# A change to a kernel

A Trainium2 kernel in Tile. Each change is traced through the code before it is run; then its result is given, and at the end why.

## The inputs

From the reference program:

~~~python
kernel_name = 'mk_adj_seq_d1_adj_256_870abe'
def setup_inputs(seed: int = 0):
    np.random.seed(seed)
    _w = jnp.asarray
    def _rec_inputs():
        import jax
        import jax.numpy as jnp
        _gk = jax.random.key(seed)
        x = -9.806e-05 + 1 * jax.random.normal(jax.random.fold_in(_gk, 1), (16, 1024, 256), jnp.float32)
        _a = jax.random.bernoulli(jax.random.fold_in(_gk, 2), 0.00390625, (1024, 1024))
        _a = jnp.logical_or(_a, jnp.swapaxes(_a, -1, -2))
        _a = jnp.logical_or(_a, jnp.eye(1024, dtype=bool))
        _af = _a.astype(jnp.float32)
        _af = _af * jax.random.uniform(jax.random.fold_in(_gk, 3), (1024, 1024), jnp.float32, 0.05, 0.189921)
        adj = _af
        return x, adj
    x, adj = _rec_inputs()
    def _L0_gnn_setup():
        import jax, jax.numpy as jnp
        import numpy as np
        B, C, D = (16, 128, 256)
        key = jax.random.key(seed)
        ks = jax.random.split(key, 12)
        s = 0.05
        return {'h_t': jax.random.normal(ks[0], (B, C, D), jnp.float32), 'A_a': jax.random.normal(ks[1], (C, C), jnp.float32) * s, 'A_m': jax.random.normal(ks[2], (C, C), jnp.float32) * s, 'W1': jax.random.normal(ks[3], (2 * D, D), jnp.float32) * s, 'b1': jax.random.normal(ks[4], (D,), jnp.float32) * s, 'W2': jax.random.normal(ks[5], (D, 1), jnp.float32) * s, 'b2': jax.random.normal(ks[6], (1,), jnp.float32) * s, 'Wa': jax.random.normal(ks[7], (D, D), jnp.float32) * s, 'ba': jax.random.normal(ks[8], (D,), jnp.float32) * s, 'Wm': jax.random.normal(ks[9], (D, D), jnp.float32) * s, 'bm': jax.random.normal(ks[10], (D,), jnp.float32) * s, 'beta1': jnp.float32(1.0), 'beta2': jnp.float32(1.0), 'beta3': jnp.float32(1.0)}
    _L0_gnn_all = _L0_gnn_setup()
    _L0_gnn_in = {k: v for k, v in _L0_gnn_all.items() if k in ('W1', 'b1', 'W2', 'b2', 'Wa', 'ba', 'Wm', 'bm', 'beta1', 'beta2', 'beta3', )}
    del _L0_gnn_all
    return {
        "x": x,
        "adj": adj,
        "L0_gnn_W1": _L0_gnn_in["W1"],
        "L0_gnn_b1": _L0_gnn_in["b1"],
        "L0_gnn_W2": _L0_gnn_in["W2"],
        "L0_gnn_b2": _L0_gnn_in["b2"],
        "L0_gnn_Wa": _L0_gnn_in["Wa"],
        "L0_gnn_ba": _L0_gnn_in["ba"],
        "L0_gnn_Wm": _L0_gnn_in["Wm"],
        "L0_gnn_bm": _L0_gnn_in["bm"],
        "L0_gnn_beta1": _L0_gnn_in["beta1"],
        "L0_gnn_beta2": _L0_gnn_in["beta2"],
        "L0_gnn_beta3": _L0_gnn_in["beta3"],
    }
~~~

## The kernel

This version passes the check below.

~~~python
from contextlib import ExitStack
import concourse.bass as bass
import concourse.tile as tile
from concourse import bass_isa, mybir
from concourse._compat import with_exitstack
FP = mybir.dt.float32
FR = mybir.dt.float32r
I32 = mybir.dt.int32
AF = mybir.ActivationFunctionType
ALU = mybir.AluOpType
AX = mybir.AxisListType
P = 128
@with_exitstack
def kernel_body(
    ctx: ExitStack,
    tc: tile.TileContext,
    x: bass.AP,
    xT: bass.AP,
    adj: bass.AP,
    adjT: bass.AP,
    W1: bass.AP,
    b1: bass.AP,
    W2: bass.AP,
    b2: bass.AP,
    Wa: bass.AP,
    ba: bass.AP,
    Wm: bass.AP,
    bm: bass.AP,
    beta1: bass.AP,
    beta2: bass.AP,
    beta3: bass.AP,
    out: bass.AP,
):
    nc = tc.nc
    B, N, D = x.shape
    NT = N // P
    DC = D // P
    GB = 4
    NG = B // GB
    GD = GB * D
    W = 64
    NW = P // W
    TW = 5
    E = TW * P
    S = 24
    U = W // 2
    V = 16
    FROM = [0, 11, 24, 37, 48]
    NEW = [0] + [v + V for v in FROM[:-1]]
    RC = 5 + S
    BIG = float(N * N)
    assert D == 256 and DC == 2 and NW == 2 and S % 8 == 0 and FROM[-1] + V == W and len(FROM) == TW
    const = ctx.enter_context(tc.tile_pool(name="const", bufs=1))
    dram = ctx.enter_context(tc.tile_pool(name="dram", bufs=1, space=bass.MemoryType.DRAM))
    table = [dram.tile([N, 2 * GD], FP, name=f"table{g}") for g in range(NG)]
    adj_flat = adjT.rearrange("v (u one) -> (v u) one", one=1)
    x_rows = x.rearrange("b n d -> n b d")
    xT_rows = xT.rearrange("b (c p) n -> p (b c) n", p=P)
    def load_rows(src, n, name, engine=nc.scalar, at_=None):
        t = const.tile([P, n], FP, name=name) if at_ is None else at_
        engine.dma_start(t, bass.AP(tensor=src.tensor, offset=src.offset, ap=[[0, P], [1, n]]))
        return t
    def load_weights(src, name, engine=nc.scalar):
        t = const.tile([P, DC, D], FP, name=name)
        engine.dma_start(t, src.rearrange("(c p) k -> p c k", p=P))
        return t
    w_u = load_weights(W1[0:D], "w_u")
    def fixed(shape, name, dt=FP):
        return const.tile(shape, dt, name=name)
    ones = fixed([P, 2], "ones")
    nc.vector.memset(ones[:, 0:1], 1.0)
    nc.vector.memset(ones[:, 1:2], -1.0)
    nc.scalar.activation(fixed([P, 2], "gated"), ones, AF.Sigmoid)
    ukey = fixed([P, N], "ukey")
    nc.vector.tensor_tensor_scan(ukey, ones[:, 0:1].to_broadcast([P, N]), ones[:, 1:2].to_broadcast([P, N]),
                                 float(N + 1), ALU.mult, ALU.add)
    upto = fixed([P, E], "upto")
    nc.vector.tensor_scalar(upto, ukey[:, :E], -1.0, float(N), ALU.mult, ALU.add)
    rows32 = fixed([P, 32], "rows32")
    nc.vector.transpose(rows32, upto[:, :32])
    row = rows32[:, 0:1]
    for q in range(1, P // 32):
        sl = slice(32 * q, 32 * q + 32)
        nc.vector.tensor_scalar(row[sl], row[sl], float(32 * q), None, ALU.add)
    late = fixed([P, 1], "late")
    nc.vector.tensor_scalar(late, row, float(W), None, ALU.is_ge)
    soon = fixed([P, 1], "soon")
    nc.vector.tensor_scalar(soon, row, float(W), None, ALU.is_lt)
    inw = fixed([P, 1], "inw")
    nc.vector.scalar_tensor_tensor(inw, late, -float(W), row, ALU.mult, ALU.add)
    bounds = fixed([P, 2, TW], "bounds")
    for j in range(TW):
        nc.gpsimd.memset(bounds[:, 0, j:j + 1], float(NEW[j]))
        nc.gpsimd.memset(bounds[:, 1, j:j + 1], float(FROM[j]))
    reached = fixed([P, TW], "reached")
    nc.vector.tensor_scalar(reached, bounds[:, 0, :], inw, None, ALU.is_le)
    start_ = fixed([P, TW], "start_")
    nc.vector.tensor_scalar(start_, upto[:, :TW], float(P), BIG, ALU.mult, ALU.add)
    nc.vector.tensor_tensor(start_, start_, reached, ALU.mult)
    nc.vector.tensor_scalar(start_, start_, -BIG, None, ALU.add)
    until = fixed([P, 1], "until")
    nc.vector.tensor_scalar(bounds[:, 1, :], bounds[:, 1, :], inw, None, ALU.is_le, ALU.add, accum_out=until)
    nc.vector.tensor_scalar(until, until, float(P), None, ALU.mult)
    place = fixed([P, TW, V], "place")
    for j in range(TW):
        nc.gpsimd.tensor_copy(place[:, j, :], upto[:, FROM[j]:FROM[j] + V])
    ident = fixed([P, P], "ident")
    nc.vector.tensor_scalar(ident, upto[:, :P], row, None, ALU.is_equal)
    slot, nth = fixed([P, E], "slot"), upto[:, :S]
    for j in range(TW):
        for half in range(2):
            nc.gpsimd.tensor_copy(
                slot[:, j * P + half * W:j * P + half * W + W].rearrange("p (e f g) -> p e f g", e=2, f=8),
                upto[:, j * P:(j + 1) * P].rearrange("p (e g half f) -> p half e f g", e=2, g=4, half=2)[:, half ^ j % 2])
    spot = fixed([P, 2], "spot")
    before = fixed([P, P], "before")
    for j in range(2):
        nc.vector.scalar_tensor_tensor(before, slot[:, j * P:(j + 1) * P], float(-j * P), ident, ALU.add, ALU.mult,
                                       accum_out=spot[:, j:j + 1])
    nc.vector.tensor_scalar(before, upto[:, :P], row, None, ALU.is_gt)
    nc.vector.tensor_scalar(before[:, W:], before[:, W:], late, None, ALU.mult)
    slot_of = fixed([P, NW, TW], "slot_of")
    for j in range(2):
        nc.vector.tensor_scalar(slot_of[:, 0, j::2], upto[:, j:TW:2], float(P), spot[:, j:j + 1], ALU.mult, ALU.add)
    nc.vector.tensor_copy(slot_of[:, 1, :], slot_of[:, 0, :])
    unit = fixed([P, P], "unit", FR)
    nc.vector.tensor_scalar(unit, upto[:, :P], 0.0, None, ALU.is_ge)
    edge = fixed([P, 1], "edge")
    nc.vector.tensor_scalar(edge, inw, 0.0, None, ALU.is_equal)
    def spread(parts, v):
        nc.vector.tensor_copy(parts, v)
        nc.vector.tensor_tensor(parts[W:], v[W:], parts[W:].bitcast(FP), ALU.subtract)
        nc.vector.tensor_scalar(parts, parts.bitcast(FP), edge, None, ALU.mult)
    b1_p = fixed([P, D], "b1_p", FR)
    bias_p = fixed([P, D], "bias_p", FR)
    uidx = const.tile([P, NT * NW, TW], I32, name="uidx")
    vidx = const.tile([P, NT * NW, TW], I32, name="vidx")
    val = const.tile([P, NT * NW, TW], FP, name="val")
    onehot = const.tile([P, NT * NW, TW, V], mybir.dt.bfloat16, name="onehot")
    whose = const.tile([P, NT * NW, E], mybir.dt.uint8, name="whose")
    thr = const.tile([P, NT], FP, name="thr")
    rest = const.tile([P, NT], FP, name="rest")
    nc.gpsimd.memset(val, 0.0)
    turns = const.tile([P, NT + 1], I32, name="turns")
    main = ctx.enter_context(ExitStack())
    gat = main.enter_context(tc.tile_pool(name="gat", bufs=1))
    one = main.enter_context(tc.tile_pool(name="one", bufs=1))
    big = main.enter_context(tc.tile_pool(name="big", bufs=2))
    hts = main.enter_context(tc.tile_pool(name="hts", bufs=1))
    wk = main.enter_context(tc.tile_pool(name="wk", bufs=3))
    lst = ExitStack()
    lists_done = lst.close
    lst = lst.enter_context(tc.tile_pool(name="lst", bufs=1))
    psc = main.enter_context(tc.tile_pool(name="psc", bufs=2, space=bass.MemoryType.PSUM))
    psa = main.enter_context(tc.tile_pool(name="psa", bufs=1, space=bass.MemoryType.PSUM))
    psm = main.enter_context(tc.tile_pool(name="psm", bufs=3, space=bass.MemoryType.PSUM))
    def small(name):
        return psm.tile([P, 512], FP, name="misc")
    def aside(vt):
        return psc.tile([P, GD], FP, name="pc") if vt < EARLY - 1 else small("pl")
    NF = 8
    at_slot, free = {}, list(range(NF))
    EARLY = 4
    fetched = []
    for i in range(NF):
        fetched.append(gat.tile([P, 2 * GD], FP, name=f"fetched{i}"))
    for unset in (fetched[NF - 3][:, :GD], fetched[NF - 2], fetched[NF - 1][:, GD:]):
        nc.gpsimd.memset(unset, 0.0)
    def lists(vt):
        key = fetched[vt + 1][:, :N] if vt < EARLY else lst.tile([P, N], FP, name="key", bufs=1)
        (nc.sync if vt < EARLY else nc.gpsimd).dma_start(key, adjT[vt * P:(vt + 1) * P, :])
        yield "load"
        R = lst.tile([P, RC], FP, name="R", bufs=4)
        top = R[:, 5:5 + S]
        count = lst.tile([P, 1], FP, name="count", bufs=4)
        unread = whose[:, vt * NW:(vt + 1) * NW, :].rearrange("p w e -> p (w e)")[:, :N]
        for c in range(0, N, N if vt < EARLY else N // 2):
            c = slice(c, c + (N if vt < EARLY else N // 2))
            nc.vector.scalar_tensor_tensor(key[:, c], key[:, c], 0.0, ukey[:, c], ALU.not_equal, ALU.mult)
            yield "op"
        yield "slot"
        nc.scalar.activation(unread, key, AF.Sign, accum_out=count)
        yield "cut"
        cand = lst.tile([P, N // P, 8], FP, name="cand", bufs=2)
        for c in range(N // P):
            nc.vector.max(cand[:, c, :], key[:, c * P:(c + 1) * P])
            if c < N // P - 1:
                yield "op"
        yield "cut"
        cut = lst.tile([P, 1], FP, name="cut", bufs=2)
        nc.vector.tensor_reduce(cut, cand[:, :, 7], AX.X, ALU.max)
        yield "op"
        keys = cand.rearrange("p c e -> p (c e)")
        nc.vector.scalar_tensor_tensor(keys, keys, cut, keys, ALU.is_ge, ALU.mult)
        yield "op"
        for s in range(0, S, 8):
            nc.vector.max(top[:, s:s + 8], keys)
            yield "op"
            if s + 8 < S:
                nc.vector.scalar_tensor_tensor(keys, keys, top[:, s + 7:s + 8], keys, ALU.is_lt, ALU.mult)
                yield "op"
        used = lst.tile([P, S], FP, name="used", bufs=4)
        nc.vector.tensor_scalar(used, top, 0.0, None, ALU.is_gt, ALU.add, accum_out=R[:, 0:1])
        yield "op"
        nc.vector.tensor_scalar(R[:, 2:3], row, float(N), float(vt * P * N), ALU.mult, ALU.add)
        yield "op"
        nc.vector.memset(R[:, 3:4], 1.0)
        yield "op"
        nc.vector.tensor_copy(R[:, 4:5], inw)
        yield "op"
        ahead_ = lst.tile([P, TW], FP, name="ahead", bufs=4)
        nc.vector.tensor_scalar(ahead_, reached, R[:, 0:1], None, ALU.mult)
        yield "step"
        pw = aside(vt)
        nc.tensor.matmul(pw[:, :TW], before, ahead_, start=True, stop=True)
        yield "wait"
        first = R[:, 1:2]
        from_ = lst.tile([P, TW], FP, name="from", bufs=4)
        nc.vector.tensor_tensor(from_, pw[:, :TW], start_, ALU.add)
        yield "op"
        nc.vector.tensor_reduce(first, from_, AX.X, ALU.max)
        yield "op"
        held = lst.tile([P, 1], FP, name="held", bufs=4)
        nc.vector.tensor_scalar(held, first, -1.0, until, ALU.mult, ALU.add)
        yield "op"
        nc.vector.tensor_scalar(held, held, 0.0, R[:, 0:1], ALU.max, ALU.min)
        yield "op"
        nc.vector.tensor_tensor(R[:, 0:1], held, first, ALU.add)
        yield "op"
        nc.vector.tensor_tensor(rest[:, vt:vt + 1], count, held, ALU.subtract)
        yield "cut"
        mark = lst.tile([P, E], FP, name="made", bufs=1)
        nc.vector.tensor_scalar(mark, slot, R[:, 0:1], None, ALU.is_lt)
        yield "op"
        none = lst.tile([P, 1], FP, name="none", bufs=4)
        nc.vector.tensor_scalar(none, held, 0.0, float(N + 1), ALU.is_equal, ALU.mult)
        yield "op"
        nc.vector.tensor_scalar(held, held, -1.0, None, ALU.add)
        yield "op"
        nc.vector.scalar_tensor_tensor(mark, slot, first, mark, ALU.is_ge, ALU.mult)
        yield "op"
        last = lst.tile([P, 1], FP, name="last", bufs=4)
        nc.vector.scalar_tensor_tensor(used, nth, held, top, ALU.is_equal, ALU.mult, accum_out=last)
        yield "op"
        nc.vector.tensor_tensor(thr[:, vt:vt + 1], last, none, ALU.add)
        yield "op"
        RR = lst.tile([P, NW, RC], FP, name="RR", bufs=2)
        few = lst.tile([P, E], mybir.dt.uint8, name="few", bufs=2)
        yield "slot"
        for w, mine in enumerate((soon, late)):
            nc.vector.tensor_scalar(RR[:, w, :], R, mine, None, ALU.mult)
        yield "step"
        nc.gpsimd.tensor_copy(few, mark)
        for w in range(NW):
            for h in range(2):
                nc.gpsimd.dma_start(whose[h * W:(h + 1) * W, vt * NW + w, :], few[w * W:(w + 1) * W])
        pe = aside(vt)
        for j in range(TW):
            nc.tensor.matmul(pe[:, j * NW * RC:(j + 1) * NW * RC], mark[:, j * P:(j + 1) * P],
                             RR.rearrange("p w r -> p (w r)"), start=True, stop=True)
        M = NW * TW
        L = lst.tile([P, M, RC], FP, name="L", bufs=2)
        nc.scalar.copy(L.rearrange("p (w j) r -> p w j r", w=NW),
                       pe[:, :M * RC].rearrange("p (j w r) -> p w j r", w=NW, r=RC))
        yield "wait"
        s_of = lst.tile([P, M], FP, name="s_of", bufs=2)
        nc.vector.tensor_tensor(s_of, slot_of.rearrange("p w j -> p (w j)"), L[:, :, 1], ALU.subtract)
        yield "op"
        eq = lst.tile([P, M, S], FP, name="eq", bufs=1)
        nc.vector.tensor_tensor(eq, nth.unsqueeze(1).to_broadcast([P, M, S]),
                                s_of.unsqueeze(2).to_broadcast([P, M, S]), ALU.is_equal)
        yield "op"
        nc.vector.tensor_tensor(eq, eq, L[:, :, 5:], ALU.mult)
        yield "op"
        k_of = lst.tile([P, M], FP, name="k_of", bufs=2)
        nc.vector.tensor_reduce(k_of, eq, AX.X, ALU.add)
        yield "op"
        sl = slice(vt * NW, (vt + 1) * NW)
        nc.vector.tensor_scalar(uidx[:, sl].rearrange("p w j -> p (w j)"), k_of, -1.0, float(N), ALU.mult, ALU.add)
        yield "op"
        nc.vector.tensor_tensor(k_of, L[:, :, 2], k_of, ALU.subtract)
        yield "op"
        nc.vector.scalar_tensor_tensor(k_of, L[:, :, 3], -BIG, k_of, ALU.mult, ALU.add)
        yield "op"
        nc.vector.tensor_scalar(vidx[:, sl].rearrange("p w j -> p (w j)"), k_of, BIG + N, None, ALU.add)
        yield "op"
        wanted.extend((i, j) for i in range(vt * NW, (vt + 1) * NW) for j in range(TW))
        yield "cut"
        col = L.rearrange("p (w j) r -> p w j r", w=NW)
        nc.vector.tensor_tensor(
            onehot[:, sl], place.unsqueeze(1).to_broadcast([P, NW, TW, V]),
            col[:, :, :, 4:5].to_broadcast([P, NW, TW, V]), ALU.is_equal)
    wanted = []
    def fetch_val(n):
        for i, j in wanted[:n]:
            nc.gpsimd.indirect_dma_start(
                out=val[:, i, j:j + 1], out_offset=None, in_=adj_flat,
                in_offset=bass.IndirectOffsetOnAxis(ap=vidx[:, i, j:j + 1], axis=0),
                bounds_check=N * N - 1, oob_is_err=False)
        del wanted[:n]
    longest = const.tile([P, NT], FP, name="longest")
    def count_rest():
        most = const.tile([P, 1], FP, name="most")
        nc.vector.tensor_reduce(most, longest, AX.X, ALU.max)
        nc.vector.tensor_copy(turns[:, :NT], longest)
        nc.vector.tensor_copy(turns[:, NT:], most)
    due = {}
    def after(step, f):
        due.setdefault(step, []).append(f)
    FIRST = 6
    order = [(g, vt) for some in (range(FIRST), range(FIRST, NT)) for g in range(2) for vt in some]
    again = [(g, vt) for g in range(2) for vt in range(FIRST, NT)]
    order += [(g, vt) for g in range(2, NG) for vt in range(NT)]
    hTs = {}
    NH = NT + 2
    def hT_places(pool, n, first=0):
        return [pool.tile([P, GB, DC, P], FP, name=f"hT{first + i}") for i in range(n)]
    hT_free = hT_places(hts, NH)
    def drop_hT(k, step=None):
        t = hTs.pop(k)
        if step is None:
            hT_free.append(t)
        else:
            after(step, lambda: hT_free.append(t))
    def load_hT(k, engine=nc.sync):
        g, nt = k
        hTs[k] = hT_free.pop(0)
        engine.dma_start(hTs[k].rearrange("p b c n -> p (b c) n"),
                         xT_rows[:, g * GB * DC:(g + 1) * GB * DC, nt * P:(nt + 1) * P])
    def load_halves(k, step):
        g, nt = k
        t = hTs[k] = hT_free.pop(0)
        for i in range(2):
            sl = slice(i * W, (i + 1) * W)
            after(step + i, lambda sl=sl: nc.gpsimd.dma_start(
                t[sl].rearrange("p b c n -> p (b c) n"),
                xT_rows[sl, g * GB * DC:(g + 1) * GB * DC, nt * P:(nt + 1) * P]))
    def copy_h(k, engine=nc.scalar):
        g, nt = k
        engine.dma_start(table[g][nt * P:(nt + 1) * P, GD:].rearrange("n (b d) -> n b d", b=GB),
                            x_rows[nt * P:(nt + 1) * P, g * GB:(g + 1) * GB, :])
    def half_product(p, hT, wt, h, begun):
        for bb in range(2):
            for i in range(DC):
                nc.tensor.matmul(p[:, bb * D:(bb + 1) * D], hT[:, 2 * h + bb, i, :], wt[:, i, :],
                                 start=(i == 0 and not begun), stop=(i == DC - 1), skip_group_check=begun)
    def add_row(p, parts):
        nc.tensor.matmul(p, unit, parts.unsqueeze(1).to_broadcast([P, 2, D]),
                         start=True, stop=False, skip_group_check=True)
    behind = []
    def copied(step, t, p):
        if step >= ROOM and step % T in BEHIND:
            behind.append((t, p))
        else:
            nc.scalar.copy(t, p)
    def rows(k, tab=None):
        g, nt = k
        for h in range(2):
            step = yield
            c = slice(2 * h * D, (2 * h + 2) * D)
            p = small("p")
            half_product(p, hTs[k], w_u, h, False)
            t = big.tile([P, 2 * D], FP, name=f"tab{h}") if tab is None else tab[:, c]
            copied(step, t, p)
            if h == 1 and k in again:
                drop_hT(k, step + 1 if tab is None else None)
            if tab is None:
                after(step + 1, lambda t=t, c=c: nc.sync.dma_start(table[g][nt * P:(nt + 1) * P, c], t))
        if tab is not None:
            after(step + 1, lambda: nc.sync.dma_start(table[g][nt * P:(nt + 1) * P, :GD], tab))
    cuts = {}
    def halves(k):
        X = cuts[k] = [big.tile([P, GD], FR, name="X", bufs=3)]
        low = one.tile([P, GD], FP, name="low")
        for h in range(2):
            step = yield
            c = slice(2 * h * D, (2 * h + 2) * D)
            p = small("p")
            add_row(p, b1_p)
            half_product(p, hTs[order[k]], w_v, h, True)
            nc.scalar.copy(X[0][:, c], p)
            nc.scalar.copy(low[:, c], p)
        after(step + (2 if k else 1), lambda: nc.vector.tensor_tensor(low, low, X[0].bitcast(FP), ALU.subtract))
        step = yield
        X.append(big.tile([P, GD], FR, name="X", bufs=3))
        copied(step, X[1][W:], X[0][W:].bitcast(FP))
        for w in range(NW):
            step = yield
            copied(step, X[w][(1 - w) * W:(2 - w) * W], low[w * W:(w + 1) * W])
    engines = mybir.EngineType
    main.enter_context(tc.manual_schedule(
        engines={engines.PE, engines.DVE, engines.Activation, engines.Pool, engines.SP}))
    def do(step):
        for f in due.pop(step, ()):
            f()
    def go(gen, step):
        try:
            gen.send(step)
        except StopIteration:
            pass
    T = TW * NW
    BS = NG * NT
    EVS = 3
    ROOM, MORE, LISTS, AHEAD = 10, 3, 110, 14
    BEHIND = (5, 6, 7, 8)
    def where(n):
        k, s = divmod(n, T)
        w, j = divmod(s, TW)
        return k, *order[k], w, j
    def fetch(n):
        k, g, vt, w, j = where(n)
        at_slot[n] = free.pop(0)
        nc.gpsimd.indirect_dma_start(
            out=fetched[at_slot[n]], out_offset=None, in_=table[g],
            in_offset=bass.IndirectOffsetOnAxis(ap=uidx[:, vt * NW + w, j:j + 1], axis=0),
            bounds_check=N - 1, oob_is_err=False)
    def whole(pieces):
        return (said for said in pieces if said not in ("op", "slot"))
    made = [whole(lists(vt)) if vt < EARLY else lists(vt) for vt in range(NT)]
    turn = [(g, vt) for g in range(2) for vt in (*range(FIRST, NT), *range(FIRST))]
    tabs = [fetched[0][:, :GD], fetched[NF - 1][:, :GD], *(f[:, GD:] for f in fetched)]
    for i in range(NT):
        load_hT(turn[i])
        if i in (0, 1, 3, 5):
            next(made[(i + 1) // 2])
    w_v = load_weights(W1[D:2 * D], "w_v", nc.sync)
    spare_ = hT_free.pop(0)
    spare = spare_.rearrange("p b c n -> p b (c n)")
    b1_b = load_rows(b1, D, "b1_b", nc.sync, spare[:, 0])
    w2_b = load_rows(W2, D, "w2_b", nc.sync)
    b2_b = load_rows(b2, 1, "b2_b", nc.sync)
    COPIES = 2
    for i in range(COPIES):
        copy_h(turn[i], nc.sync)
    script = ("r r 0 0", "r r 1 0 0", "r r 1", "r 0 0", "r r 1", "0 2 r 1", "0 0 r r", "1 2 r 1", "v r r 2", "r 1 3",
              "h 2 1 1", "h 2 2 3 u", "2 f 2 2 w h h h", "k m 3 w 3 3 3")
    marks, pcs, accs, evs, hbs, LTs, lefts = {}, {}, {}, {}, {}, {}, {}
    def load_mark(q):
        marks[q] = big.tile([P, E], FR, name="mark")
        nc.scalar.copy(marks[q], whose[:, order[q // NW][1] * NW + q % NW, :])
    def warm(times):
        acc = psa.tile([P, 2, D], FP, name="acc")
        for i in range(times):
            nc.tensor.matmul(acc, unit, b1_p.unsqueeze(1).to_broadcast([P, 2, D]), start=True, stop=True)
    m = 0
    piece = None
    parts = halves(0)
    for t, turns_ in enumerate(script):
        step = t - 100
        do(step)
        for c in turns_.split():
            if c == "r":
                if m % 2 == 0:
                    piece = rows(turn[m // 2], tabs[m // 2] if m // 2 < len(tabs) else None)
                    next(piece)
                go(piece, step)
                if m % 2 == 0 and m // 2 + COPIES < NT:
                    copy_h(turn[m // 2 + COPIES], nc.sync)
                m += 1
            elif c == "h":
                go(parts, step)
            elif c == "v":
                fetch_val(T)
                spread(b1_p, b1_b)
                next(parts)
            elif c == "f":
                for n in range(NF):
                    fetch(n)
                    if n == 2:
                        load_hT(turn[NT + 1], nc.gpsimd)
                        w_a = load_weights(Wa, "w_a", nc.gpsimd)
                        w_m = load_weights(Wm, "w_m", nc.gpsimd)
                    elif n == 5:
                        next(made[EARLY])
            elif c == "k":
                load_hT(turn[NT])
            elif c == "u":
                fetch_val(3)
            elif c == "m":
                load_mark(0)
            elif c == "w":
                warm(6)
            else:
                next(made[int(c)], None)
    do(len(script) - 100)
    def scale_late():
        nc.vector.tensor_scalar(ba_b, ba_b, be2, None, ALU.mult)
        nc.vector.scalar_tensor_tensor(bias, bias, be3, ba_b, ALU.mult, ALU.add)
        spread(bias_p, bias)
        nc.vector.tensor_scalar(ba_c, ba_c, be2, None, ALU.mult)
        nc.vector.scalar_tensor_tensor(bias_c, bias_c, be3, ba_c, ALU.mult, ALU.add)
        nc.scalar.activation(w_a, w_a, AF.Copy, scale=be2)
        nc.scalar.activation(w_m, w_m, AF.Copy, scale=be3)
        hT_free.append(spare_)
    def expand(n):
        k, g, vt, w, j = where(n)
        pcs[n] = psc.tile([P, GD], FP, name="pc")
        for h in range(2):
            c = slice(2 * h * D, (2 * h + 2) * D)
            nc.tensor.matmul(pcs[n][:, c], marks[n // TW][:, j * P:(j + 1) * P], cuts[k][w][:, c],
                             start=True, stop=True)
    def left_adj(n):
        k, g, vt, w, j = where(n)
        i = vt * NW + w
        lefts[n] = wk.tile([P, 2 * GB - 1, V], FP, name="left", bufs=5)
        nc.scalar.activation(lefts[n][:, 1::GB, :],
                             onehot[:, vt * NW + w, j, :].unsqueeze(1).to_broadcast([P, GB // 2, V]),
                             AF.Copy, scale=val[:, vt * NW + w, j:j + 1])
    running = []
    def piece_of(r, n):
        said = next(r[0], None)
        if said is None:
            running.remove(r)
        else:
            r[1:] = said not in ("slot", "step"), n + {"load": 8, "wait": 2, "slot": 1, "step": 1}.get(said, 0)
    def fill(n, gap=True):
        for r in running:
            if r[1] == gap and r[2] <= n:
                piece_of(r, n)
                break
    def add(n):
        t = fetched[at_slot[n]][:, :GD]
        nc.vector.tensor_tensor(t, t, pcs.pop(n), ALU.add)
    def gate(n):
        t = fetched[at_slot[n]][:, :GD].rearrange("p (b d) -> p b d", b=GB)
        sc = wk.tile([P, GB], FP, name="sc")
        for b in range(GB):
            fill(n)
            nc.vector.scalar_tensor_tensor(t[:, b, :], t[:, b, :], 0.0, w2_b,
                                           ALU.max, ALU.mult, accum_out=sc[:, b:b + 1])
        gt = wk.tile([P, GB], FP, name="gt")
        nc.scalar.activation(gt, sc, AF.Sigmoid, bias=b2_b)
        if n + 1 < total:
            left_adj(n + 1)
        for b in range(GB):
            nc.scalar.activation(lefts[n][:, 2 * b, :], lefts[n][:, 1 + b // 2 * GB, :],
                                 AF.Copy, scale=gt[:, b:b + 1])
    def aggregate(n):
        left, f = lefts.pop(n), fetched[at_slot[n]]
        i, r = divmod(n, 2)
        if r == 0:
            accs[i] = psa.tile([P, 2, D], FP, name="acc")
        for b in range(GB):
            nc.tensor.matmul(accs[i][b * 2 * V:(b + 1) * 2 * V, r, :],
                             left[:, 2 * b - b % 2:2 * b - b % 2 + 2].rearrange("p k v -> p (k v)"),
                             f[:, GD + b * D:GD + (b + 1) * D], start=(r == 0), stop=True, skip_group_check=True)
    def pair_end(i):
        evs[i] = one.tile([P, 2, D], FP, name=f"ev{i % EVS}")
        nc.scalar.copy(evs[i], accs.pop(i))
    def turn_over(k, w, q, step):
        if w == 0 and q == 0:
            LTs[k] = one.tile([P, GB, 2, DC, P], FP, name="LT")
        LT = LTs[k]
        apart = k == BS - 1 and w == NW - 1
        n = k * T + w * TW
        def turn(c, of, v0, v1):
            pt = small("pt").rearrange("p (k v) -> p k v", v=W)
            for j in of:
                i, r = divmod(n + j, 2)
                nc.tensor.matmul(pt[:, :, FROM[j]:FROM[j] + V], evs[i][:, r, c * P:(c + 1) * P], ident,
                                 is_transpose=True, start=(j == of[0]), stop=True, skip_group_check=True)
            copied(step, LT[:, :, :, c, w * W + v0:w * W + v1].rearrange("p b k v -> p (b k) v"), pt[:, :, v0:v1])
        if apart:
            of = [j for j, v in enumerate(FROM) if v < (q + 1) * U and v + V > q * U]
            for c in range(DC):
                turn(c, of, q * U, (q + 1) * U)
            v = slice(w * W + q * U, w * W + (q + 1) * U)
        else:
            turn(q, range(TW), 0, W)
            if not q:
                return
            v = slice(w * W, (w + 1) * W)
        def times_h():
            m = LT.rearrange("p (b two) k c n -> p b (two k c) n", two=2)[:, :, DC:3 * DC, v]
            h = hTs[order[k]].rearrange("p (b two) c n -> p b (two c) n", two=2)[:, :, :, v]
            nc.vector.tensor_tensor(m, m, h, ALU.mult)
            if apart and q == 1:
                drop_hT(order[k])
        after(step + (1 if k == BS - 1 or w else 2), times_h)
    def block_end(k):
        g, vt = order[k]
        LT, hT = LTs[k], hTs[order[k]]
        step = yield
        for e in range(DC):
            nc.scalar.activation(hT[:, :, e, :], hT[:, :, e, :], AF.Identity, scale=be1, bias=bias_c[:, e:e + 1])
        for h in range(2):
            for i, wt in ((1, w_a), (0, w_m)):
                step = yield
                if i:
                    pz = small("pz")
                else:
                    for bb in range(2):
                        for e in range(DC):
                            nc.tensor.matmul(pz[:, bb * D + e * P:bb * D + (e + 1) * P], hT[:, 2 * h + bb, e, :], ident,
                                             is_transpose=True, start=False, stop=True, skip_group_check=True)
                for bb in range(2):
                    for c in range(DC):
                        nc.tensor.matmul(pz[:, bb * D:(bb + 1) * D], LT[:, 2 * h + bb, i if bb else 1 - i, c, :], wt[:, c, :],
                                         start=(i == 1 and bb == 0 and c == 0), stop=True, skip_group_check=True)
            o = big.tile([P, 2, D], FP, name="z", bufs=4)
            copied(step, o.rearrange("p b d -> p (b d)"), pz)
            b = g * GB + 2 * h
            after(step + 1, lambda o=o, b=b: nc.sync.dma_start(
                out[b:b + 2, vt * P:(vt + 1) * P, :].rearrange("b p d -> p b d"), o))
        del LTs[k]
        drop_hT(order[k], step + 1)
    tails = [(0, W, 0), (0, W, 1), (W, U, 2), (W + U, U, 3)]
    def tail_rows(t, v, m, f):
        g, vt = order[BS - 1]
        for i in range(P // m):
            b = g * GB + i + (f * P // m if m == W else 0)
            yield hbs[BS - 1][i * m:(i + 1) * m, f, :], t[b, vt * P + v:vt * P + v + m, :]
    def tail(parts, step):
        LT, hb = LTs[BS - 1], hbs[BS - 1]
        v, m, f = parts[0]
        c = P // m
        pz = small("pz")
        n = len(parts) * D
        nc.tensor.matmul(pz[:, :n], unit, bias_p.unsqueeze(1).to_broadcast([P, len(parts), D]),
                         start=True, stop=False, skip_group_check=True)
        for i, wt in enumerate((w_m, w_a)):
            for r in range(len(parts)):
                for d in range(DC):
                    for b in range(c):
                        bb = r * c + b
                        nc.tensor.matmul(pz[b * m:(b + 1) * m, r * D:(r + 1) * D], LT[:, bb, i if bb % 2 else 1 - i, d, v:v + m],
                                         wt[:, d, :], start=False, stop=(i == 1 and d == DC - 1), skip_group_check=True)
            if i == 0:
                step = yield
        def add():
            z = hb[:, f:f + len(parts), :]
            nc.vector.scalar_tensor_tensor(z, z, be1, pz[:, :n].rearrange("p (r d) -> p r d", d=D), ALU.mult, ALU.add)
            for part in parts:
                for i, (z, o) in enumerate(tail_rows(out, *part)):
                    (nc.scalar if i % 2 else nc.sync).dma_start(o, z)
        after(step + 1, add)
    advance = {0: (3,), 2: (3,), 4: (3,)}
    start_list = dict(zip((7, 14, 44, 82), range(EARLY, NT)))
    at, pending = {}, []
    def plan(blocks, ns):
        for k, pieces in zip(blocks, ns):
            pending.append((pieces[0], k))
            at.update((n, k) for n in pieces)
    plan(turn[NT:], ((2, 4), (8, 9), (10, 15), (19, 20), (25, 29), (30, 35), (39, 40), (45, 47)))
    for g, first in ((2, 60), (3, 140)):
        plan([(g, vt) for vt in range(NT)], ((first + 9 + 10 * i, first + 14 + 10 * i) for i in range(NT)))
    pending.extend((order.index(k) * T - T + 1, k) for k in again)
    pending.sort()
    begun = set(turn[:NT])
    end = ending = parts = piece = last = None
    def made_rows(n):
        nonlocal piece, last
        while pending and (pending[0][1] in hTs or hT_free and pending[0][0] - AHEAD <= n):
            k = pending.pop(0)[1]
            if k not in hTs:
                load_hT(k, nc.sync)
            if k not in begun:
                copy_h(k, nc.sync)
                begun.add(k)
        if n in at:
            if at[n] != last:
                last = at[n]
                piece = rows(last)
                next(piece)
            go(piece, n)
    def products(n, k, s):
        nonlocal end, ending, parts
        made_rows(n)
        if n < ROOM and s in (7, 8):
            turn_over(k, 0, s - 7, n)
        if k + 1 < BS and s in ((0, 2, 5, 6, 7) if n >= ROOM else (0, 2, 3, 5, 6)):
            if s == 0:
                parts = halves(k + 1)
                next(parts)
            go(parts, n)
        if s == 8 and n >= ROOM and k < BS:
            for q in range(2):
                turn_over(k, 0, q, n)
        if s in (4, 5, 6, 7) and 0 < k < BS:
            if s == 4:
                ending = block_end(k - 1)
                next(ending)
                go(ending, n)
            go(ending, n)
        if s == 2 and 0 < k < BS:
            for q in range(2):
                turn_over(k - 1, 1, q, n)
        if n == total - 1:
            turn_over(k, 1, 0, n)
            end = tail(tails[:2], n)
            next(end)
        elif n == total:
            go(end, n)
            turn_over(k - 1, 1, 1, n)
        if n >= total:
            end = tail([tails[2 + n - total]], n)
            next(end)
            go(end, n)
            go(end, n)
    for n in range(2):
        expand(n)
    left_adj(0)
    total = BS * T
    ahead = NF
    add(0)
    def refill():
        nonlocal ahead
        while free and ahead < total:
            fetch(ahead)
            ahead += 1
    def gather_in(n):
        aggregate(n)
        free.append(at_slot.pop(n))
        refill()
        fetch_val(1 + (n % 3 == 0))
        if n % 2:
            ends.append(n // 2)
    def pair_ends():
        while ends:
            pair_end(ends.pop(0))
    done, ends = 0, []
    def gather_to(last_in):
        nonlocal done
        while done < min(last_in, total):
            gather_in(done)
            done += 1
    for n in range(total + 2):
        k, s = divmod(n, T)
        if n < ROOM or n > total - 4:
            gather_to(n - (n < ROOM))
        pair_ends()
        if n % TW == (n < ROOM) and n // TW + 1 < total // TW:
            load_mark(n // TW + 1)
        if n + 2 < total:
            expand(n + 2)
        if n >= ROOM:
            fill(n, False)
        if n < total - 3:
            products(n, k, s)
        if n >= ROOM and n % 2 == 0:
            gather_to(n)
        if n + 1 < total:
            add(n + 1)
        if n < total:
            gate(n)
        while behind:
            nc.scalar.copy(*behind.pop(0))
        do(n)
        if n >= total - 3:
            products(n, k, s)
        if n == 1:
            bias = load_rows(bm, D, "bias", nc.sync, spare[:, 1])
            ba_b = load_rows(ba, D, "ba_b", nc.sync, spare[:, 2])
            bias_c, ba_c = fixed([P, DC], "bias_c"), fixed([P, DC], "ba_c")
            nc.sync.dma_start(bias_c, bm.rearrange("(c p) -> p c", p=P))
            nc.sync.dma_start(ba_c, ba.rearrange("(c p) -> p c", p=P))
            be1 = load_rows(beta1, 1, "be1", nc.sync)
            be2 = load_rows(beta2, 1, "be2", nc.sync)
            be3 = load_rows(beta3, 1, "be3", nc.sync)
            after(10, scale_late)
        if n == total - 6:
            hbs[BS - 1] = hT_free.pop(0).rearrange("p b c n -> p b (c n)")
            for v, m, f in tails:
                for h, o in tail_rows(x, v, m, f):
                    nc.sync.dma_start(h, o)
        for i in advance.get(n, ()):
            next(made[i], None)
        if n in start_list:
            running.append([made[start_list[n]], True, n])
            piece_of(running[-1], n)
        if n < ROOM:
            fill(n, False)
        if n == LISTS:
            assert not running and all(next(x, None) is None for x in made)
            lists_done()
            more = main.enter_context(tc.tile_pool(name="more", bufs=1))
            hT_free.extend(hT_places(more, MORE, NH))
        if n == 120:
            nc.gpsimd.partition_all_reduce(longest, rest, P, bass_isa.ReduceOp.max)
            after(n + 12, count_rest)
    do(total + 2)
    assert not due and not hTs and all(next(x, None) is None for x in made)
    main.close()
    any_left = nc.values_load(turns[0:1, NT:NT + 1], min_val=0, max_val=N,
                              skip_runtime_bounds_check_because="a count of at most N")
    with tc.If(any_left > 0):
        with ExitStack() as s2:
            fb = s2.enter_context(tc.tile_pool(name="fb", bufs=1))
            fw = s2.enter_context(tc.tile_pool(name="fw", bufs=2))
            b1_f = load_rows(b1, D, "fb_b1", nc.sync, fb.tile([P, D], FP, name="fb_b1"))
            fps = s2.enter_context(tc.tile_pool(name="fps", bufs=1, space=bass.MemoryType.PSUM))
            for vt in range(NT):
                hb = fb.tile([P, B, D], FP, name="fb_h")
                nc.sync.dma_start(hb, x_rows[vt * P:(vt + 1) * P, :, :])
                pvb = fb.tile([P, B, D], FP, name="fb_pv")
                for b in range(B):
                    hT = fw.tile([P, DC, P], FP, name="fb_hT")
                    nc.sync.dma_start(hT, xT_rows[:, b * DC:(b + 1) * DC, vt * P:(vt + 1) * P])
                    pp = fps.tile([P, D], FP, name="fb_pp")
                    for c in range(DC):
                        nc.tensor.matmul(pp, hT[:, c, :], w_v[:, c, :], start=(c == 0), stop=(c == DC - 1))
                    nc.vector.tensor_tensor(pvb[:, b, :], pp, b1_f, ALU.add)
                adj_b = fb.tile([P, N], FP, name="fb_adj")
                nc.sync.dma_start(adj_b, adjT[vt * P:(vt + 1) * P, :])
                key = fb.tile([P, N], FP, name="fb_key")
                nc.vector.scalar_tensor_tensor(key, adj_b, 0.0, ukey, ALU.not_equal, ALU.mult)
                nc.vector.scalar_tensor_tensor(key, key, thr[:, vt:vt + 1], key, ALU.is_lt, ALU.mult)
                am = fb.tile([P, 2, B, D], FP, name="fb_am")
                nc.vector.memset(am, 0.0)
                f = fb.tile([P, 2 * GD], FP, name="fb_f")
                nc.vector.memset(f, 0.0)
                n_turns = nc.values_load(turns[0:1, vt:vt + 1], min_val=0, max_val=N,
                                         skip_runtime_bounds_check_because="a count of at most N")
                with tc.For_i(0, n_turns, 1):
                    top = fw.tile([P, 8], FP, name="fb_top")
                    nc.vector.max(top, key)
                    idx = fw.tile([P, 1], I32, name="fb_idx")
                    nc.vector.tensor_scalar(idx, top[:, 0:1], -1.0, float(N), ALU.mult, ALU.add)
                    v1 = fw.tile([P, 1], FP, name="fb_val")
                    pick = fw.tile([P, N], FP, name="fb_pick", bufs=1)
                    nc.vector.scalar_tensor_tensor(pick, ukey, top[:, 0:1], adj_b, ALU.is_equal, ALU.mult,
                                                   accum_out=v1)
                    nc.vector.scalar_tensor_tensor(key, key, top[:, 0:1], key, ALU.is_lt, ALU.mult)
                    for g in range(NG):
                        nc.gpsimd.indirect_dma_start(
                            out=f, out_offset=None, in_=table[g],
                            in_offset=bass.IndirectOffsetOnAxis(ap=idx, axis=0),
                            bounds_check=N - 1, oob_is_err=False)
                        sc = fw.tile([P, GB], FP, name="fb_sc")
                        for b in range(GB):
                            hid = fw.tile([P, D], FP, name="fb_hid")
                            nc.vector.tensor_tensor(hid, f[:, b * D:(b + 1) * D], pvb[:, g * GB + b, :], ALU.add)
                            nc.vector.scalar_tensor_tensor(hid, hid, 0.0, w2_b, ALU.max, ALU.mult,
                                                           accum_out=sc[:, b:b + 1])
                        wt = fw.tile([P, GB], FP, name="fb_wt")
                        nc.scalar.activation(wt, sc, AF.Sigmoid, bias=b2_b)
                        nc.vector.tensor_scalar(wt, wt, v1, None, ALU.mult)
                        for b in range(GB):
                            hu = f[:, GD + b * D:GD + (b + 1) * D]
                            gb = g * GB + b
                            nc.vector.scalar_tensor_tensor(am[:, 0, gb, :], hu, v1, am[:, 0, gb, :],
                                                           ALU.mult, ALU.add)
                            nc.vector.scalar_tensor_tensor(am[:, 1, gb, :], hu, wt[:, b:b + 1], am[:, 1, gb, :],
                                                           ALU.mult, ALU.add)
                nc.vector.tensor_tensor(am[:, 0], am[:, 0], hb, ALU.mult)
                ob = out[:, vt * P:(vt + 1) * P, :].rearrange("b p d -> p b d")
                nc.sync.dma_start(hb, ob)
                for b in range(B):
                    pt = fps.tile([P, 2, DC, P], FP, name="fb_pt")
                    lt = fw.tile([P, 2, DC, P], FP, name="fb_lt")
                    for k in range(2):
                        for c in range(DC):
                            nc.tensor.transpose(pt[:, k, c, :], am[:, k, b, c * P:(c + 1) * P], ident)
                    nc.vector.tensor_copy(lt, pt)
                    pz = fps.tile([P, D], FP, name="fb_pz")
                    for k, w in enumerate((w_m, w_a)):
                        for c in range(DC):
                            nc.tensor.matmul(pz, lt[:, k, c, :], w[:, c, :],
                                             start=(k == 0 and c == 0), stop=(k == 1 and c == DC - 1))
                    nc.vector.tensor_tensor(hb[:, b, :], pz, hb[:, b, :], ALU.add)
                nc.sync.dma_start(ob, hb)
_W = ["W1", "b1", "W2", "b2", "Wa", "ba", "Wm", "bm", "beta1", "beta2", "beta3"]
_OUTS = [((16, 1024, 256), "float32")]
def kernel(**inputs):
    import numpy as _np
    import concourse.bacc as _bacc
    import concourse.tile as _tile
    from concourse import mybir as _mybir
    from concourse.bass_utils import run_bass_kernel_spmd as _run
    nc = _bacc.Bacc("TRN2", target_bir_lowering=False, num_devices=1)
    x, adj = _np.asarray(inputs["x"]), _np.asarray(inputs["adj"])
    laid = {"x": x, "xT": x.transpose(0, 2, 1), "adj": adj, "adjT": adj.T}
    for name in _W:
        a = _np.asarray(inputs["L0_gnn_" + name])
        laid[name] = a if name in ("W1", "Wa", "Wm") else a.reshape(-1)
    arrays, args = {}, []
    for name, a in laid.items():
        a = _np.ascontiguousarray(a)
        arrays[f"in_{name}_dram"] = a
        args.append(nc.dram_tensor(f"in_{name}_dram", a.shape, _mybir.dt.from_np(a.dtype), kind="ExternalInput").ap())
    for i, (shape, dtype) in enumerate(_OUTS):
        dt = _mybir.dt.from_np(_np.dtype(dtype))
        args.append(nc.dram_tensor(f"out_{i}_dram", shape, dt, kind="ExternalOutput").ap())
    with _tile.TileContext(nc) as tc:
        kernel_body(tc, *args)
    r = _run(nc, [arrays], core_ids=[0])
    return r.results[0]["out_0_dram"]
~~~

## The check

Each version is built for the chip and then run in the instruction-level simulator with its race detector on. The run must end, and the outputs must be finite and agree with the reference within bounds. A version can fail by a data race, a semaphore race, a deadlock, NaN or inf, wrong values, a read of memory that it has not written, or a refusal by the build. The simulator fills memory that was never written with NaN and refuses most reads of bytes that still belong to an earlier tile. Tile gives a tile its slot at its first write; tiles of one tag take their slots in the order in which the code first writes them, while other ready work may be reordered; a deadlock over slots is found when the kernel is built.

## Change 1, to the kernel above

~~~diff
--- before.py
+++ after.py
@@ -307,10 +307,9 @@
     due = {}
     def after(step, f):
         due.setdefault(step, []).append(f)
-    FIRST = 6
-    order = [(g, vt) for some in (range(FIRST), range(FIRST, NT)) for g in range(2) for vt in some]
-    again = [(g, vt) for g in range(2) for vt in range(FIRST, NT)]
-    order += [(g, vt) for g in range(2, NG) for vt in range(NT)]
+    TWICE = 2
+    order = [(g, vt) for g in range(NG) for vt in range(NT)]
+    again = [(1, vt) for vt in range(NT - TWICE, NT)]
     hTs = {}
     NH = NT + 2
     def hT_places(pool, n, first=0):
@@ -401,7 +400,7 @@
     T = TW * NW
     BS = NG * NT
     EVS = 3
-    ROOM, MORE, LISTS, AHEAD = 10, 3, 110, 14
+    ROOM, MORE, LISTS, AHEAD = 10, 3, 70, 14
     BEHIND = (5, 6, 7, 8)
     def where(n):
         k, s = divmod(n, T)
@@ -417,7 +416,7 @@
     def whole(pieces):
         return (said for said in pieces if said not in ("op", "slot"))
     made = [whole(lists(vt)) if vt < EARLY else lists(vt) for vt in range(NT)]
-    turn = [(g, vt) for g in range(2) for vt in (*range(FIRST, NT), *range(FIRST))]
+    turn = [(g, vt) for g in range(2) for vt in (*range(NT - TWICE, NT), *range(NT - TWICE))]
     tabs = [fetched[0][:, :GD], fetched[NF - 1][:, :GD], *(f[:, GD:] for f in fetched)]
     for i in range(NT):
         load_hT(turn[i])
@@ -467,7 +466,6 @@
                 for n in range(NF):
                     fetch(n)
                     if n == 2:
-                        load_hT(turn[NT + 1], nc.gpsimd)
                         w_a = load_weights(Wa, "w_a", nc.gpsimd)
                         w_m = load_weights(Wm, "w_m", nc.gpsimd)
                     elif n == 5:
@@ -512,7 +510,7 @@
         if said is None:
             running.remove(r)
         else:
-            r[1:] = said not in ("slot", "step"), n + {"load": 8, "wait": 2, "slot": 1, "step": 1}.get(said, 0)
+            r[1:] = said not in ("slot", "step"), n + {"load": 5, "wait": 2, "slot": 1, "step": 1}.get(said, 0)
     def fill(n, gap=True):
         for r in running:
             if r[1] == gap and r[2] <= n:
@@ -635,18 +633,17 @@
                     (nc.scalar if i % 2 else nc.sync).dma_start(o, z)
         after(step + 1, add)
     advance = {0: (3,), 2: (3,), 4: (3,)}
-    start_list = dict(zip((7, 14, 44, 82), range(EARLY, NT)))
+    start_list = dict(zip((7, 12, 23, 34), range(EARLY, NT)))
     at, pending = {}, []
     def plan(blocks, ns):
         for k, pieces in zip(blocks, ns):
             pending.append((pieces[0], k))
             at.update((n, k) for n in pieces)
-    plan(turn[NT:], ((2, 4), (8, 9), (10, 15), (19, 20), (25, 29), (30, 35), (39, 40), (45, 47)))
+    plan(turn[NT:], ((2, 4), (11, 14), (19, 24), (25, 28), (29, 34), (39, 44), (49, 54), (59, 64)))
     for g, first in ((2, 60), (3, 140)):
         plan([(g, vt) for vt in range(NT)], ((first + 9 + 10 * i, first + 14 + 10 * i) for i in range(NT)))
     pending.extend((order.index(k) * T - T + 1, k) for k in again)
     pending.sort()
-    begun = set(turn[:NT])
     end = ending = parts = piece = last = None
     def made_rows(n):
         nonlocal piece, last
@@ -654,12 +651,10 @@
             k = pending.pop(0)[1]
             if k not in hTs:
                 load_hT(k, nc.sync)
-            if k not in begun:
-                copy_h(k, nc.sync)
-                begun.add(k)
         if n in at:
             if at[n] != last:
                 last = at[n]
+                copy_h(last, nc.sync)
                 piece = rows(last)
                 next(piece)
             go(piece, n)
~~~

### Trace

1. The hunks, in order.
 - `FIRST = 6` becomes `TWICE = 2`. `order` becomes plain group-major order of (g, vt), and `again` shrinks from four entries to (1,6), (1,7).
 - `LISTS` goes from 110 to 70: the trip at which pool `lst` is closed and pool `more` opened.
 - `turn` is written with `NT - TWICE` = 6, so its values are unchanged: 6, 7, 0..5 for g=0, then g=1.
 - The script's `load_hT(turn[NT + 1], nc.gpsimd)` is removed (tag slots of `hT`).
 - The "load" delay of a running list goes from 8 trips to 5.
 - `start_list` trips go from (7,14,44,82) to (7,12,23,34).
 - The `plan` trips for group 1 change, and `begun` goes.
 - `copy_h` moves from load time to the first piece of a block's rows.

2. Order against tables. k=0..7 is group 0 and k=8..15 is group 1, so fetches from `table[1]` begin at n=80. `refill` runs up to NF=8 ahead: after `gather_in(n)` it fetches n+8. Fetch 80 is issued when 72 is gathered, at trip 72. Group 1's last row pieces are at (59,64), and their table store is in `after(step + 1)`, so trip 65. `copy_h(last)` for (1,5) is issued at trip 59. All table writes therefore precede trip 72 in code, and Tile's dependency tracking orders the fetch after them. Group 2 is used from n=160, fetched at 152; its last pieces are 60+9+70=139 and 144, with the store at 145. Group 3 is used from 240, fetched at 232; last pieces 219 and 224. Closed.

3. Do planned trips collide, or fail to reach all 16 pieces? The pairs (2,4), (11,14), (19,24), (25,28), (29,34), (39,44), (49,54), (59,64) are disjoint. Group 2 begins at 69,74. Each `go(piece, n)` serves h=0 then h=1. Between (25,28) and (29,34) `piece` changes only at 29, after 28. Closed.

4. Are lists ready when used? Block k=vt for vt=4 runs at n=40, so fetch 40 is issued at trip 32. The list of vt=4 had `next(made[EARLY])` in the script ("load"), and starts running at 7. vt=5 starts at 12, needed at fetch 50, trip 42; vt=6 starts at 23, needed at trip 52; vt=7 at 34, needed at trip 62. In code order `uidx` must be written before the fetch, otherwise the fetch reads unwritten bytes.
 Pieces per list after load: op 2, slot 1, cut 1, cand 7 op plus cut, cut-reduce op 1, keys op 1, max/filter 3+2=5, used/R/R/R 4, step 1, wait 1, from..rest 5 op plus cut, mark.. 6 op, slot 1, step, wait, s_of..vidx 8 with the last yield being "cut", then the end. The sum is 2+1+1+8+2+5+4+1+1+6+6+1+1+1+8+1, about 49 pieces.
 `gate` calls `fill(n)` four times per trip, each running one piece of the first eligible list; `fill(n, False)` handles slot and step pieces one per trip. So about 4 gap pieces per trip: 43/4 is about 11 trips, plus delays at two slots, two steps and two waits (1+1+1+2+1+2, about 8 trips). A list spans about 16 to 19 trips alone.

5. vt=4 by hand. At n=7 `piece_of` runs the first mask (N//2), since "load" was consumed in the script; it says "op". Trip 8: second "op", "slot" (not gap, due 9). Trip 9: n < ROOM, so `fill(n, False)` runs at the end of the trip: Sign, "cut", due 9. Trip 10: gap fills run four cand. Trip 11: the remaining four, ending in "cut". Trip 12: cut, keys, max, filter. Trip 13: max, filter, max, used. Trip 14: R2, R3, R4, then ahead "step", due 15. Trip 15: matmul, "wait", due 17. Trip 17: from, first, held, held. Trip 18: R0, rest "cut", mark, none. Trip 19: held, mark, last, thr. Trip 20: RR and few are allocated, "slot", due 21. Trip 21: RR, "step", due 22. Trip 22: matmuls and copy, "wait", due 24. Trip 24: s_of, eq, eq, k_of. Trip 25: uidx, k_of, k_of, vidx. Trip 26: onehot, end. uidx is written at trip 25, before trip 32. Closed.

6. vt=5 starts at 12: it says "load" and is due at 17. The first list has precedence in `running`, but vt=5 uses gap calls left over. From 17 to 19 vt=4 takes all four calls. Trip 20 leaves three: two ops, slot. Trip 21: `fill(n, False)` serves vt=4 first and breaks, and vt=5's slot is due 21 as well, so it waits until 22, where vt=4's step takes the call; at 23 vt=5 runs Sign. From its Sign at 23, spans as in step 5: vt=4 went from Sign at 9 to uidx at 25, 16 trips; vt=5 gets to about 39 to 41. That estimate assumed nine closing calls, so the count is redone exactly in the next step.

7. Correction of steps 4 to 6, call by call. After `vidx` there is `yield "op"`, then `wanted.extend` and `yield "cut"`, then `onehot`: ten closing calls, uidx being the fifth. From Sign to `yield "step"` there are 8+2+5+4+1=20 gap calls; from `from_` to the second slot 6+6+1=13.
 - vt=4: uidx at 25; `wanted` and onehot at 26, leaving two calls.
 - vt=5: Sign 23. Cand calls: four at 23, two at 26; 27, 28, 29 give four each; `R4` and `ahead` at 30. Matmul 31, due 33. Thirteen calls at 33, 34, 35 and one at 36. RR 37, PE matmul 38, due 40. uidx at 41; end 42 with two calls left.
 - vt=6: loaded at 23, due 28. Two ops at 30, slot at 31, Sign 32 with four cand, three at 36, four each at 37, 38, 39 (19 in all), `ahead` at 42. Matmul 43, due 45. 45, 46, 47, slot 48, RR 49, matmul 50, due 52. uidx at 53, end at 54.
 - vt=7: loaded at 34, due 39. One op at 42, op and slot at 43, Sign 44 with four cand, three at 48, four each at 49, 50, 51 (19), `ahead` at 54. Matmul 55, due 57. 57, 58, 59, slot 60, RR 61, matmul 62, due 64. At 64: s_of, eq, eq, k_of. uidx at 65.

8. The fetch trips, corrected too. From trip 10, `if n >= ROOM and n % 2 == 0: gather_to(n)` gathers n-2 and n-1, and each gather frees one slot for fetch j+8. Fetch 40 goes out at trip 34, 50 at 44, 60 at 54, 70 at 64. This call stands before `gate(n)`.
 - vt=4: 25 before 34. vt=5: 41 before 44. vt=6: 53 before 54. vt=7: 65 after 64.
 So fetch 70, `ap=uidx[:, vt * NW + w, j:j + 1]` with index 14, j=0, and also fetch 71, are issued before any code writes `uidx[:, 14:16]`. `uidx` has no memset; only `val` has. Tile can order the later write after this read, but cannot supply data.

9. Does the shared single `key` slot deadlock first? The vt=6 load on Pool at trip 23 waits for vt=5's last cand, at DVE trip 27. DVE until then needs `add(28)`, whose fetch went out at trip 22, ahead of the load. For vt=7, the load at 34 waits for cand at 37, which needs `add(38)`, fetched at 32. No cycle.

10. hT slots. Eight script loads, `spare_` and the `k` load use all ten. (1,6) is dropped after its rows at 4; (1,7) loads then. `scale_late` returns the spare at 10. At trip 29 at most 7 group-0 blocks plus (1,0), (1,1), (1,2) are held, ten in all. Later trips hold fewer, since one group-0 block leaves per ten trips. `again` reloads (1,6), (1,7) near trips 131 and 141, with `more` opened at 70. The assert at 70 holds, since vt=7 ends at 66.

11. `copy_h` without `begun`: each group-1 block occurs once in `at` with `last` changing, so its h half is stored once, before group 1's fetches. The reloads of `again` do not copy twice. Closed.

12. Weighing: the certain fault is the row gather for n=70 and 71 at trip 64, one trip before the list of vt=7 writes its indices. It is fixed by code order, so no schedule avoids it. The forecast is a read of never-written index memory; if the junk indices were merely dropped by `oob_is_err=False`, stale rows would give wrong values instead.

Verdict before the run: it reads memory that it has not written, or goes out of bounds (chance of passing: 12 in 100).

### Result

The version read memory that it had not written, or went out of bounds.

~~~text
RuntimeError: Attempt to read data for sbuf tensor uidx_141 (id: 29) accessed memory that's uninitialized
~~~

## Trying a fix

Step 8 found it: the uninitialized `uidx_141` is `uidx`, read by fetches 70 and 71 at trip 64, while vt=7 writes it at 65. `refill` can hold a fetch until that write is in the code; an earlier start than 34 leaves the list behind vt=6's pieces.

~~~diff
--- before.py
+++ after.py
@@ -278,4 +278,5 @@
         sl = slice(vt * NW, (vt + 1) * NW)
         nc.vector.tensor_scalar(uidx[:, sl].rearrange("p w j -> p (w j)"), k_of, -1.0, float(N), ALU.mult, ALU.add)
+        listed.append(vt)
         yield "op"
         nc.vector.tensor_tensor(k_of, L[:, :, 2], k_of, ALU.subtract)
@@ -292,4 +293,5 @@
             col[:, :, :, 4:5].to_broadcast([P, NW, TW, V]), ALU.is_equal)
     wanted = []
+    listed = []
     def fetch_val(n):
         for i, j in wanted[:n]:
@@ -701,5 +703,5 @@
     def refill():
         nonlocal ahead
-        while free and ahead < total:
+        while free and ahead < total and where(ahead)[2] in listed:
             fetch(ahead)
             ahead += 1
~~~

Fetches 70 and 71 move from trip 64 to 66, behind the index write at 65 and ahead of `add(70)` at 69. The new risk is a slot starved past its use, but only these two wait. The tight second matter is `val`: vt=7 enters `wanted` at 66, trip 68 gathers n=70 to 72, and `left_adj(70)` reads at 69. The list ends before `LISTS`, 70. A table or hT fault hidden behind the first remains possible. Chance of passing: 84 in 100.

The patched version passed the check.

The run bears out the cure: each gather now stands behind the write of its own list's `uidx`; the patched version was not run on a chip. By the trace's count only fetches 70 and 71 move, giving up two trips of their look-ahead. All starts and plans of the change stay. The guard covers the gathers in `refill`; `val` still keeps up only by the trip count and has no such guard. At trip 68 it is the `val` entries of n=70 to 72 that `fetch_val` fetches; `gather_in` itself takes 66 and 67 there.

## Why change 1 failed

The deciding rule is the code's issue order: a later write cannot supply an earlier read. Of `uidx`, `vidx` and `val` only `val` has a memset. In the passing kernel `order` put (0,7) at k=13, so its first fetch was at trip 124, for a list started at 82. A chip would be harmed too: that gather would take stale words as row numbers, with out-of-range ones passed over by `oob_is_err=False`.

The trace in hindsight. Steps 7 and 8 decide it: the call-by-call replay holds on a recount, and the patched version, which delays only gathers whose list is unwritten, passed.

False steps:
- Step 2, "when 72 is gathered, at trip 72": 72 is gathered at trip 74. Its fetches 160 and 240 likewise go out at 154 and 234, not at 152 and 232. Its ordering still holds.
- Step 4, "fetch 40 is issued at trip 32", with trips 42, 52 and 62 after it: they are 34, 44, 54 and 64, as step 8 corrects. Step 5's "before trip 32" inherits this. Step 4 also counts nine closing calls, about 49 in all; they are ten, 50 in all, as step 7 corrects. Its "43/4" is too low as well: only the four pieces that follow a slot or a step are not gap calls, so 46 of the 50 are.
- Step 10, "at most 7 group-0 blocks": block 1's place is freed at 28, so six remain at 29, and (1,3) takes that place at 29; ten in all still holds. "Later trips hold fewer" is wrong: the places freed at 38, 48 and 58 are taken again by loads at 39, 49 and 59. The reloads of `again` are entered at 131 and 141, but with `AHEAD` = 14 and places free they go out at 117 and 127.

The message settles the choice left in step 12: the unwritten index is caught before any wrong row matters.

To carry over. When blocks are reordered so that an index list is needed sooner, replay the shared call budget list by list and compare the trip of each index write with the trip where the look-ahead gather is issued, down to its place within the trip.
